# Banded attention: filler matmuls on the Tensor engine before the probability transposes, with a zeroed operand and a reordered pair of waits

A Trainium2 kernel in raw Bass, reviewed for correctness before it was run.

## The reference

~~~python
import numpy as np
import jax
import jax.numpy as jnp
def _softmax(x, axis=-1):
    return jax.nn.softmax(x, axis=axis)
def _gelu(x):
    return jax.nn.gelu(x, approximate=True)
def _silu(x):
    return jax.nn.silu(x)
def _sigmoid(x):
    return jax.nn.sigmoid(x)
def _layernorm(x, axis=-1, eps=1e-05):
    m = jnp.mean(x, axis=axis, keepdims=True)
    v = jnp.var(x, axis=axis, keepdims=True)
    return (x - m) / jnp.sqrt(v + eps)
def _scatter_add(tgt, idx, src, axis=0):
    return tgt.at[idx].add(src)
def _segment_sum(src, seg, n):
    return jax.ops.segment_sum(src, seg, n)
kernel_name = 'mk_hybrid_d1_jaxref_r8_0e3858'
def setup_inputs(seed: int=0):
    np.random.seed(seed)
    _w = jnp.asarray
    def _L0_attn_a_setup():
        import jax, jax.numpy as jnp
        import numpy as np
        EMBED_DIM = 128
        NUM_HEADS = 16
        HEAD_DIM = EMBED_DIM // NUM_HEADS
        CHUNK_SIZE = 10
        LEFT_CONTEXT = 25
        RIGHT_CONTEXT = 0
        NEG_INF = -1e+30
        def chunk_attention_mask(seq_len: int) -> jnp.ndarray:
            i = jnp.arange(seq_len)[:, None]
            j = jnp.arange(seq_len)[None, :]
            chunk_start = i // CHUNK_SIZE * CHUNK_SIZE
            chunk_end = jnp.minimum(chunk_start + CHUNK_SIZE, seq_len)
            in_chunk = (j >= chunk_start) & (j < chunk_end)
            in_left = (j >= i - LEFT_CONTEXT) & (j < chunk_start)
            in_right = (j >= chunk_end) & (j < jnp.minimum(seq_len, i + RIGHT_CONTEXT + 1))
            allowed = in_chunk | in_left | in_right
            return jnp.where(allowed, 0.0, NEG_INF).astype(jnp.float32)
        key = jax.random.key(seed)
        ks = jax.random.split(key, 9)
        B, S, E = (2, 256, EMBED_DIM)
        s = 1.0 / np.sqrt(E)
        return {'hidden_states': jax.random.normal(ks[0], (B, S, E), jnp.float32), 'Wq': jax.random.normal(ks[1], (E, E), jnp.float32) * s, 'bq': jax.random.normal(ks[2], (E,), jnp.float32) * 0.02, 'Wk': jax.random.normal(ks[3], (E, E), jnp.float32) * s, 'bk': jax.random.normal(ks[4], (E,), jnp.float32) * 0.02, 'Wv': jax.random.normal(ks[5], (E, E), jnp.float32) * s, 'bv': jax.random.normal(ks[6], (E,), jnp.float32) * 0.02, 'Wo': jax.random.normal(ks[7], (E, E), jnp.float32) * s, 'bo': jax.random.normal(ks[8], (E,), jnp.float32) * 0.02}
    _L0_attn_a_in = _L0_attn_a_setup()
    def _L0_attn_b_setup():
        import jax, jax.numpy as jnp
        import numpy as np
        N_HEADS = 16
        key = jax.random.key(seed)
        ks = jax.random.split(key, 9)
        B, S, E = (2, 256, 128)
        s = 1.0 / np.sqrt(E)
        return {'x': jax.random.normal(ks[0], (B, S, E), jnp.float32), 'Wq': jax.random.normal(ks[1], (E, E), jnp.float32) * s, 'bq': jax.random.normal(ks[2], (E,), jnp.float32) * 0.01, 'Wk': jax.random.normal(ks[3], (E, E), jnp.float32) * s, 'bk': jax.random.normal(ks[4], (E,), jnp.float32) * 0.01, 'Wv': jax.random.normal(ks[5], (E, E), jnp.float32) * s, 'bv': jax.random.normal(ks[6], (E,), jnp.float32) * 0.01, 'Wo': jax.random.normal(ks[7], (E, E), jnp.float32) * s, 'bo': jax.random.normal(ks[8], (E,), jnp.float32) * 0.01}
    _L0_attn_b_in = _L0_attn_b_setup()
    def _L0_ffn_setup():
        import jax, jax.numpy as jnp
        import numpy as np
        N_EXPERTS = 32
        TOP_K = 8
        N_GROUP = 4
        TOPK_GROUP = 2
        ROUTED_SCALING = 2.5
        def _gate(x, gate_w, gate_bias):
            T, E = (x.shape[0], gate_w.shape[0])
            logits = jnp.einsum('th,eh->te', x, gate_w)
            scores = jax.nn.sigmoid(logits)
            scores_choice = scores + gate_bias[None, :]
            grp = scores_choice.reshape(T, N_GROUP, E // N_GROUP)
            top2, _ = jax.lax.top_k(grp, 2)
            group_scores = top2.sum(-1)
            _, grp_idx = jax.lax.top_k(group_scores, TOPK_GROUP)
            group_mask = jax.nn.one_hot(grp_idx, N_GROUP, dtype=scores.dtype).sum(1)
            expert_mask = jnp.repeat(group_mask, E // N_GROUP, axis=1)
            masked = jnp.where(expert_mask > 0, scores_choice, 0.0)
            _, topk_idx = jax.lax.top_k(masked, TOP_K)
            topk_w = jnp.take_along_axis(scores, topk_idx, axis=1)
            topk_w = topk_w / (topk_w.sum(-1, keepdims=True) + 1e-20)
            topk_w = topk_w * ROUTED_SCALING
            return (topk_idx, topk_w)
        def _mlp(x, wg, wu, wd):
            return jnp.einsum('...i,hi->...h', jax.nn.silu(jnp.einsum('...h,ih->...i', x, wg)) * jnp.einsum('...h,ih->...i', x, wu), wd)
        key = jax.random.key(seed)
        ks = jax.random.split(key, 9)
        B, S, H, I = (2, 64, 128, 64)
        w = 0.02
        return {'hidden_states': jax.random.normal(ks[0], (B, S, H), jnp.float32), 'gate_w': jax.random.normal(ks[1], (N_EXPERTS, H), jnp.float32) * w, 'gate_bias': jax.random.normal(ks[2], (N_EXPERTS,), jnp.float32) * w, 'expert_gate': jax.random.normal(ks[3], (N_EXPERTS, I, H), jnp.float32) * w, 'expert_up': jax.random.normal(ks[4], (N_EXPERTS, I, H), jnp.float32) * w, 'expert_down': jax.random.normal(ks[5], (N_EXPERTS, H, I), jnp.float32) * w, 'shared_gate': jax.random.normal(ks[6], (2 * I, H), jnp.float32) * w, 'shared_up': jax.random.normal(ks[7], (2 * I, H), jnp.float32) * w, 'shared_down': jax.random.normal(ks[8], (H, 2 * I), jnp.float32) * w}
    _L0_ffn_in = _L0_ffn_setup()
    _d = {'L0_attn_a_hidden_states': _L0_attn_a_in['hidden_states'], 'L0_attn_a_Wq': _L0_attn_a_in['Wq'], 'L0_attn_a_bq': _L0_attn_a_in['bq'], 'L0_attn_a_Wk': _L0_attn_a_in['Wk'], 'L0_attn_a_bk': _L0_attn_a_in['bk'], 'L0_attn_a_Wv': _L0_attn_a_in['Wv'], 'L0_attn_a_bv': _L0_attn_a_in['bv'], 'L0_attn_a_Wo': _L0_attn_a_in['Wo'], 'L0_attn_a_bo': _L0_attn_a_in['bo'], 'L0_attn_b_Wq': _L0_attn_b_in['Wq'], 'L0_attn_b_bq': _L0_attn_b_in['bq'], 'L0_attn_b_Wk': _L0_attn_b_in['Wk'], 'L0_attn_b_bk': _L0_attn_b_in['bk'], 'L0_attn_b_Wv': _L0_attn_b_in['Wv'], 'L0_attn_b_bv': _L0_attn_b_in['bv'], 'L0_attn_b_Wo': _L0_attn_b_in['Wo'], 'L0_attn_b_bo': _L0_attn_b_in['bo'], 'L0_ffn_gate_w': _L0_ffn_in['gate_w'], 'L0_ffn_gate_bias': _L0_ffn_in['gate_bias'], 'L0_ffn_expert_gate': _L0_ffn_in['expert_gate'], 'L0_ffn_expert_up': _L0_ffn_in['expert_up'], 'L0_ffn_expert_down': _L0_ffn_in['expert_down'], 'L0_ffn_shared_gate': _L0_ffn_in['shared_gate'], 'L0_ffn_shared_up': _L0_ffn_in['shared_up'], 'L0_ffn_shared_down': _L0_ffn_in['shared_down']}
    _x0 = _d['L0_attn_a_hidden_states']
    _d['L0_attn_a_hidden_states'] = jax.random.normal(jax.random.fold_in(jax.random.key(seed), 1), (4, 1024, 128), dtype=_x0.dtype)
    del _x0
    return _d
def reference(L0_attn_a_hidden_states, L0_attn_a_Wq, L0_attn_a_bq, L0_attn_a_Wk, L0_attn_a_bk, L0_attn_a_Wv, L0_attn_a_bv, L0_attn_a_Wo, L0_attn_a_bo, L0_attn_b_Wq, L0_attn_b_bq, L0_attn_b_Wk, L0_attn_b_bk, L0_attn_b_Wv, L0_attn_b_bv, L0_attn_b_Wo, L0_attn_b_bo, L0_ffn_gate_w, L0_ffn_gate_bias, L0_ffn_expert_gate, L0_ffn_expert_up, L0_ffn_expert_down, L0_ffn_shared_gate, L0_ffn_shared_up, L0_ffn_shared_down):
    def _L0_attn_a_ref(hidden_states, Wq, bq, Wk, bk, Wv, bv, Wo, bo):
        import jax, jax.numpy as jnp
        import numpy as np
        EMBED_DIM = 128
        NUM_HEADS = 16
        HEAD_DIM = EMBED_DIM // NUM_HEADS
        CHUNK_SIZE = 10
        LEFT_CONTEXT = 25
        RIGHT_CONTEXT = 0
        NEG_INF = -1e+30
        def chunk_attention_mask(seq_len: int) -> jnp.ndarray:
            i = jnp.arange(seq_len)[:, None]
            j = jnp.arange(seq_len)[None, :]
            chunk_start = i // CHUNK_SIZE * CHUNK_SIZE
            chunk_end = jnp.minimum(chunk_start + CHUNK_SIZE, seq_len)
            in_chunk = (j >= chunk_start) & (j < chunk_end)
            in_left = (j >= i - LEFT_CONTEXT) & (j < chunk_start)
            in_right = (j >= chunk_end) & (j < jnp.minimum(seq_len, i + RIGHT_CONTEXT + 1))
            allowed = in_chunk | in_left | in_right
            return jnp.where(allowed, 0.0, NEG_INF).astype(jnp.float32)
        B, S, E = hidden_states.shape
        H, D = (NUM_HEADS, HEAD_DIM)
        scaling = D ** (-0.5)
        def proj(x, W, b):
            y = jnp.einsum('bse,fe->bsf', x, W) + b
            return y.reshape(B, S, H, D).transpose(0, 2, 1, 3)
        q = proj(hidden_states, Wq, bq) * scaling
        k = proj(hidden_states, Wk, bk)
        v = proj(hidden_states, Wv, bv)
        scores = jnp.einsum('bhsd,bhtd->bhst', q, k)
        scores = scores + chunk_attention_mask(S)[None, None]
        probs = jax.nn.softmax(scores, axis=-1)
        out = jnp.einsum('bhst,bhtd->bhsd', probs, v)
        out = out.transpose(0, 2, 1, 3).reshape(B, S, E)
        out = jnp.einsum('bse,fe->bsf', out, Wo) + bo
        return out
    def _L0_attn_b_ref(x, Wq, bq, Wk, bk, Wv, bv, Wo, bo):
        import jax, jax.numpy as jnp
        import numpy as np
        N_HEADS = 16
        B, S, E = x.shape
        H = N_HEADS
        D = E // H
        q = (x @ Wq.T + bq).reshape(B, S, H, D)
        k = (x @ Wk.T + bk).reshape(B, S, H, D)
        v = (x @ Wv.T + bv).reshape(B, S, H, D)
        scores = jnp.einsum('bqnd,bknd->bnqk', q, k) / jnp.sqrt(jnp.float32(D))
        attn = jax.nn.softmax(scores, axis=1)
        out = jnp.einsum('bnqk,bknd->bnqd', attn, v)
        out = out.transpose(0, 2, 1, 3).reshape(B, S, E)
        return out @ Wo.T + bo
    def _L0_ffn_ref(hidden_states, gate_w, gate_bias, expert_gate, expert_up, expert_down, shared_gate, shared_up, shared_down):
        import jax, jax.numpy as jnp
        import numpy as np
        N_EXPERTS = 32
        TOP_K = 8
        N_GROUP = 4
        TOPK_GROUP = 2
        ROUTED_SCALING = 2.5
        def _gate(x, gate_w, gate_bias):
            T, E = (x.shape[0], gate_w.shape[0])
            logits = jnp.einsum('th,eh->te', x, gate_w)
            scores = jax.nn.sigmoid(logits)
            scores_choice = scores + gate_bias[None, :]
            grp = scores_choice.reshape(T, N_GROUP, E // N_GROUP)
            top2, _ = jax.lax.top_k(grp, 2)
            group_scores = top2.sum(-1)
            _, grp_idx = jax.lax.top_k(group_scores, TOPK_GROUP)
            group_mask = jax.nn.one_hot(grp_idx, N_GROUP, dtype=scores.dtype).sum(1)
            expert_mask = jnp.repeat(group_mask, E // N_GROUP, axis=1)
            masked = jnp.where(expert_mask > 0, scores_choice, 0.0)
            _, topk_idx = jax.lax.top_k(masked, TOP_K)
            topk_w = jnp.take_along_axis(scores, topk_idx, axis=1)
            topk_w = topk_w / (topk_w.sum(-1, keepdims=True) + 1e-20)
            topk_w = topk_w * ROUTED_SCALING
            return (topk_idx, topk_w)
        def _mlp(x, wg, wu, wd):
            return jnp.einsum('...i,hi->...h', jax.nn.silu(jnp.einsum('...h,ih->...i', x, wg)) * jnp.einsum('...h,ih->...i', x, wu), wd)
        orig_shape = hidden_states.shape
        H = orig_shape[-1]
        residuals = hidden_states
        x = hidden_states.reshape(-1, H)
        topk_idx, topk_w = _gate(x, gate_w, gate_bias)
        g = jnp.einsum('th,eih->eti', x, expert_gate)
        u = jnp.einsum('th,eih->eti', x, expert_up)
        outs = jnp.einsum('eti,ehi->eth', jax.nn.silu(g) * u, expert_down)
        outs_t = jnp.transpose(outs, (1, 0, 2))
        gathered = jnp.take_along_axis(outs_t, topk_idx[:, :, None], axis=1)
        final = (gathered * topk_w[:, :, None]).sum(1)
        shared = _mlp(residuals, shared_gate, shared_up, shared_down)
        return final.reshape(orig_shape) + shared
    x = L0_attn_a_hidden_states
    x = x + _L0_attn_a_ref(_layernorm(x, axis=-1), L0_attn_a_Wq, L0_attn_a_bq, L0_attn_a_Wk, L0_attn_a_bk, L0_attn_a_Wv, L0_attn_a_bv, L0_attn_a_Wo, L0_attn_a_bo)
    x = x + _L0_ffn_ref(_layernorm(x, axis=-1), L0_ffn_gate_w, L0_ffn_gate_bias, L0_ffn_expert_gate, L0_ffn_expert_up, L0_ffn_expert_down, L0_ffn_shared_gate, L0_ffn_shared_up, L0_ffn_shared_down)
    x = x + _L0_attn_b_ref(_layernorm(x, axis=-1), L0_attn_b_Wq, L0_attn_b_bq, L0_attn_b_Wk, L0_attn_b_bk, L0_attn_b_Wv, L0_attn_b_bv, L0_attn_b_Wo, L0_attn_b_bo)
    x = x + _L0_ffn_ref(_layernorm(x, axis=-1), L0_ffn_gate_w, L0_ffn_gate_bias, L0_ffn_expert_gate, L0_ffn_expert_up, L0_ffn_expert_down, L0_ffn_shared_gate, L0_ffn_shared_up, L0_ffn_shared_down)
    return x
_drawn_inputs = setup_inputs
def setup_inputs(seed=0):
    import zlib
    import numpy as np
    out = dict(_drawn_inputs(seed))
    spreads = {}
    factors = {'L0_attn_a_bq': 3.86,
     'L0_attn_a_bk': 64.0,
     'L0_attn_b_bq': 6.746,
     'L0_attn_b_bk': 6.889,
     'L0_attn_b_bo': 21.548,
     'L0_ffn_gate_w': 8.0,
     'L0_ffn_gate_bias': 8.0,
     'L0_ffn_expert_gate': 8.0,
     'L0_ffn_expert_up': 8.0,
     'L0_ffn_expert_down': 8.0,
     'L0_ffn_shared_gate': 7.723,
     'L0_ffn_shared_up': 7.866,
     'L0_ffn_shared_down': 7.821}
    for name, (base, spread) in spreads.items():
        noise = np.random.default_rng([zlib.crc32(name.encode()), seed]).standard_normal(out[name].shape)
        drawn = base * np.exp(spread * noise) if base else spread * noise
        out[name] = jnp.asarray(drawn.astype(out[name].dtype))
    for name, factor in factors.items():
        out[name] = (out[name] * factor).astype(out[name].dtype)
    return out
~~~

## The kernel before

This version passed the check below.

Parts that the change does not touch are left out, as marked.

~~~python
from contextlib import ExitStack
import numpy as np
import concourse.bass as bass
from concourse import mybir
F32 = mybir.dt.float32
F16 = mybir.dt.float16
BF16 = mybir.dt.bfloat16
ALU = mybir.AluOpType
ACT = mybir.ActivationFunctionType
AX = mybir.AxisListType
P = 128
B, S, E = 4, 1024, 128
T = B * S
NT = T // P
BT = S // P
NH, D = 16, 8
NG, GH = 4, 4
BLK = 512
NBLK = T // BLK
TB = BLK // P
SCALE = float(D) ** -0.5
EPS = 1e-5
CHUNK, LEFT = 10, 25
QT = 100
KW = QT + LEFT
NQT = -(-S // QT)
QPAD = NQT * QT
KPAD = QPAD + LEFT
HH = NH // 2
VA = D + 1
QS = 64
VSLOT = 32
NEXP, INTER = 32, 64
NPAIR = NEXP // 2
EGRP, EPG = 4, 8
TOPG = 2
ROUTED = 2.5
BIG = 1e30
WSCALE = 16.0
ASCALE = 4.0
NU = NPAIR + 1
ONE = 1
# ... lines 43 to 51 left out
class Mem:
# ... lines 53 to 58 left out
    def sb(self, name, shape, dt=F32):
        return self.ctx.enter_context(self.nc.sbuf_tensor(f"{self.stage}_{name}", shape, dt))
    def ps(self, name, shape, dt=F32):
        return self.ctx.enter_context(self.nc.psum_tensor(f"{self.stage}_{name}", shape, dt))
    def sem(self, name, by=None, credits=0):
        s = self.ctx.enter_context(self.nc.semaphore(f"{self.stage}_{name}"))
# ... lines 65 to 67 left out
    def start(self, eng, name):
        for s, by, credits in self.sems:
            if by == name:
                eng.sem_inc(s, ONE + credits)
def product(pe, out, w, i, hi, lo, start=True, stop=True):
    pe.matmul(out, w[:, i, 0, :], hi, start=start, stop=False)
    pe.matmul(out, w[:, i, 0, :], lo, start=False, stop=False)
# ... lines 75 to 115 left out
def layernorm_transposed(nc, stage, c, x, xnT, pad=0, scores=None):
    with Mem(nc, stage) as m:
# ... lines 118 to 122 left out
        xs = m.sb("xs", [P, 2, BLK])
        turned = m.ps("turned", [P, 2, BLK])
        logits = m.ps("logits", [P, 2, BLK])
        chain, var_ready, std_ready = m.sem("chain", "dve"), m.sem("var_ready", "dve"), m.sem("std_ready", "act")
# ... lines 127 to 131 left out
        def _(dve):
            m.start(dve, "dve")
            L = Chain(dve, chain).link
# ... lines 135 to 138 left out
                last = dve.bn_aggr(mv[:, t, :], stats[:, t, :])
            L(last)
            dve.tensor_scalar(std[:, :], mv[:, :, 1], EPS, None, ALU.add).then_inc(var_ready, 1)
            dve.wait_ge(std_ready, ONE + 1)
            L(dve.reciprocal(rstd[:, :], std[:, :]))
            def normalise(k, u):
                dve.wait_ge(turned_ready, ONE + k)
                for j in range(TB):
                    t = k * TB + j
                    last = dve.tensor_scalar(xn[:, u, j, :], tile_at(x, t), tile_at(mv, t)[:, 0:1], rstd[:, bass.ds(t, 1)], ALU.subtract, ALU.mult)
                last.then_inc(xn_ready, 1)
            def low_part(k, u):
                dve.wait_ge(high_ready, ONE + k + 1)
                at = bass.ds(k * BLK + pad, BLK)
                dve.tensor_tensor(xnT[:, 1, at], turned[:, u, :], xnT[:, 0, at],
                                  ALU.subtract).then_inc(low_ready, 1)
            def pair_of(k, last):
                for u in range(2):
                    if not (last and u == 1):
                        normalise(k + (u + 1), (u + 1) % 2)
                    low_part(k + u, u)
            normalise(0, 0)
            with dve.Fori(0, NBLK // 2 - 1) as pair:
                pair_of(pair * 2, False)
            pair_of(NBLK - 2, True)
        @block.tensor
        def _(pe):
            m.start(pe, "pe")
            def logits_of(k, u):
                pe.wait_ge(xs_ready, ONE + k + 2)
                pe.wait_ge(logits_read, ONE + k)
                for j in range(TB):
                    last = pe.matmul(logits[:, u, j * NEXP:(j + 1) * NEXP], xs[:, u, j * P:(j + 1) * P],
                                     c["gate_w"][:, :], start=(j == 0), stop=True, skip_group_check=True)
                last.then_inc(logits_ready, 1)
            def pair_of(k, first):
                for u in range(2):
                    pe.wait_ge(xn_ready, ONE + k + u + 1)
                    pe.wait_ge(low_ready, ONE + k + u)
                    for j in range(TB):
                        last = pe.transpose(turned[:, u, j * P:(j + 1) * P], xn[:, u, j, :], c["ident"][:, :])
                    last.then_inc(turned_ready, 1)
                    if scores is not None and not (first and u == 0):
                        logits_of(k + (u - 1), 1 - u)
            pair_of(0, True)
            with pe.Fori(1, NBLK // 2) as pair:
                pair_of(pair * 2, False)
            if scores is not None:
                logits_of(NBLK - 1, 1)
        @block.scalar
        def _(act):
            m.start(act, "act")
            act.wait_ge(var_ready, ONE + 1)
            act.activation(std[:, :], std[:, :], ACT.Sqrt).then_inc(std_ready, 1)
            if scores is not None:
                act.preload_act_table_set("sigmoid_and_others")
            def score_of(k, u):
                act.wait_ge(logits_ready, ONE + k + 1)
                act.activation(scores[:, bass.ds(k * TB, TB), :], logits[:, u, 0:TB * NEXP].rearrange("p (t e) -> p t e", t=TB),
                               ACT.Sigmoid).then_inc(logits_read, 1)
            def pair_of(k, first):
                for u in range(2):
                    act.wait_ge(turned_ready, ONE + k + u + 2)
                    if scores is not None:
                        act.activation(xs[:, u, :], turned[:, u, :], ACT.Copy).then_inc(xs_ready, 1)
                    act.activation(xnT[:, 0, bass.ds(k * BLK + (u * BLK + pad), BLK)], turned[:, u, :], ACT.Copy).then_inc(high_ready, 1)
                    if scores is not None and not (first and u == 0):
                        score_of(k + (u - 1), 1 - u)
            pair_of(0, True)
            with act.Fori(1, NBLK // 2) as pair:
                pair_of(pair * 2, False)
            if scores is not None:
                score_of(NBLK - 1, 1)
class Projections:
    UNITS = 2 * NG * (S // BLK)
    QUNITS = UNITS // 2
    RING = 4
    ON_ACT = 2
    def __init__(self, m, c, att, xnT, by_head, pads, hcols, gcols, banks):
        self.c, self.att, self.xnT, self.banks = c, att, xnT, banks
        self.pad, self.hpad, self.gpad = pads
        self.by_head = "qk".index(by_head)
        self.low_rows = [c["low_q"], c["low_k"]]
        self.high = m.sb("high", [P, self.RING, BLK], F16)
        self.parts = m.sb("parts", [P, 2, BLK], F16)
        self.HB = m.sb("HB", [P, NH, hcols], F16)
        self.GR = m.sb("GR", [P, NG, gcols], F16)
        self.proj_ready, self.high_ready = m.sem("proj_ready", "pe"), m.sem("high_ready", "act")
        self.parts_done, self.parts_ready, self.heads_done = m.sem("parts_done", "dve"), m.sem("parts_ready", "dve"), m.sem("heads_done", "act", 2)
    def unit(self, u):
        g, h = divmod(u // 2, S // BLK)
        return u % 2, g, h
    def clear_pads(self, pool, sem):
        n = 0
        for t, lo, hi in ((self.xnT, 0, self.pad), (self.xnT, self.pad + T, self.xnT.shape[2]), (self.HB, 0, self.hpad),
                          (self.HB, self.hpad + S, self.HB.shape[2]), (self.GR, 0, self.gpad), (self.GR, self.gpad + S, self.GR.shape[2])):
            if hi > lo:
                pool.memset(t[:, :, lo:hi], 0.0).then_inc(sem, 1)
                n += 1
        return n
    def on_pe(self, pe, b):
        for u in range(self.UNITS):
            kind, g, h = self.unit(u)
            at = bass.ds(b * S + (self.pad + h * BLK), BLK)
            bank = self.banks[u % self.RING]
            if u >= self.RING:
                pe.wait_ge(self.parts_done, ONE + b * self.UNITS + u - self.RING + 1)
            weight = (kind ^ self.by_head) * NG + g
            product(pe, bank, self.c[self.att + "parts"], weight, self.xnT[:, 0, at], self.xnT[:, 1, at], stop=False)
            pe.matmul(bank, self.c["bias_parts"][:, "ab".index(self.att[0]), weight, :], self.c["ones2"][:, :],
                      start=False, stop=True).then_inc(self.proj_ready, 1)
    def values_on_pe(self, pe, b, starts, rows, ready):
        w = self.c[self.att + "parts"]
        for i, start in enumerate(starts):
            bank, j = self.banks[i // TB], i % TB
            if j == 0:
                pe.wait_ge(self.parts_done, ONE + (b + 1) * self.UNITS - self.RING + i // TB + 1)
            at = bass.ds(b * S + start, rows)
            out = bank[0:rows, j * P:(j + 1) * P]
            pe.matmul(out, self.xnT[:, 0, at], w[:, 2 * NG, 0, :], start=(j == 0), stop=False, skip_group_check=True)
            pe.matmul(out, self.xnT[:, 0, at], w[:, 2 * NG, 1, :], start=False, stop=False, skip_group_check=True)
            last = pe.matmul(out, self.xnT[:, 1, at], w[:, 2 * NG, 0, :], start=False, stop=True, skip_group_check=True)
            if j == TB - 1 or i == len(starts) - 1:
                last.then_inc(ready, 1)
    def on_act(self, act, b):
        for u in range(self.UNITS):
            kind, g, h = self.unit(u)
            act.wait_ge(self.proj_ready, ONE + b * self.UNITS + u + 1)
            if u >= self.RING:
                act.wait_ge(self.parts_done, ONE + b * self.UNITS + u - self.RING + 1)
            act.activation(self.high[:, u % self.RING, :], self.banks[u % self.RING], ACT.Copy).then_inc(self.high_ready, 1)
            if kind == 1:
                act.wait_ge(self.parts_ready, ONE + b * self.QUNITS + u // 2 + 1)
                for n4 in range(self.ON_ACT):
                    last = act.activation(self.HB[:, GH * g + n4, self.hpad + h * BLK:self.hpad + (h + 1) * BLK], self.parts[:, u // 2 % 2, :],
                                          ACT.Copy, scale=self.c["head_rows"][:, n4:n4 + 1])
                last.then_inc(self.heads_done, 1)
    def on_dve(self, dve, b):
        for u in range(self.UNITS):
            kind, g, h = self.unit(u)
            high, whole = self.high[:, u % self.RING, :], self.banks[u % self.RING]
            dve.wait_ge(self.high_ready, ONE + b * self.UNITS + u + 1)
            if kind == 0:
                dve.wait_ge(self.parts_done, ONE + b * self.UNITS + u)
                dve.wait_ge(self.heads_done, ONE + b * self.QUNITS + u // 2)
                buf = u // 2 % 2
                ch = Chain(dve, self.parts_ready, b * self.QUNITS + u // 2)
                ch.link(dve.scalar_tensor_tensor(self.parts[:, buf, :], high, self.low_rows[self.by_head][:, 0:1], whole, ALU.mult, ALU.add))
                for n4 in range(self.ON_ACT, GH):
                    last = dve.tensor_scalar(self.HB[:, GH * g + n4, self.hpad + h * BLK:self.hpad + (h + 1) * BLK], self.parts[:, buf, :],
                                             self.c["head_rows"][:, n4:n4 + 1], None, ALU.mult)
            else:
                last = dve.scalar_tensor_tensor(self.GR[:, g, self.gpad + h * BLK:self.gpad + (h + 1) * BLK],
                                                high, self.low_rows[1 - self.by_head][:, 0:1], whole, ALU.mult, ALU.add)
            last.then_inc(self.parts_done, 1)
def project_out(pe, c, att, out, attT, n):
    for j in range(TB):
        o = out[:, j * P:(j + 1) * P]
        pe.matmul(o, attT[:, (n * TB + j) * P:(n * TB + j + 1) * P], c[att + "WoT"][:, :], start=(j == 0), stop=False, skip_group_check=True)
        last = pe.matmul(o, c["ones"][0:1, :], c[att + "bo"][0:1, :], start=False, stop=True, skip_group_check=True)
    return last
def banded_attention(nc, c, x, xnT):
    NSTEP = 2 * NQT
    FRONT = NSTEP + 1
    NVG = -(-NQT // TB)
    with Mem(nc, "band") as m:
        score = m.ps("score", [P, 2, 2, BLK])
        turned = m.ps("turned", [P, 2, BLK])
        outp = m.ps("outp", [P, BLK])
        outT = m.ps("outT", [P, BLK])
        pr = Projections(m, c, "a_", xnT, "k", (LEFT, LEFT, 0), KPAD + QT, QPAD + QT, [score[:, u // 2, u % 2, :] for u in range(4)])
        vw = m.sb("vw", [P, NQT * NH, VA])
        shift = m.sb("shift", [P, 2, HH], BF16)
        prob = m.sb("prob", [P, 2, HH, KW])
        probT = m.sb("probT", [P, 2, HH, QT])
        rden = m.sb("rden", [P, NH])
        on = m.sb("on", [P, NH, D])
        attT = m.sb("attT", [P, QPAD])
        cleared, v_ready, v_done = m.sem("cleared", "pool"), m.sem("v_ready", "pe"), m.sem("v_done", "dve")
        score_ready, shift_ready, shifted = m.sem("score_ready", "pe"), m.sem("shift_ready", "dve"), m.sem("shifted", "pe")
        prob_ready, turned_ready = m.sem("prob_ready", "act"), m.sem("turned_ready", "pe", 1)
        probT_ready, half_done = m.sem("probT_ready", "dve"), m.sem("half_done", "pe", 1)
        on_ready, onT_ready, attT_ready = m.sem("on_ready", "dve"), m.sem("onT_ready", "pe"), m.sem("attT_ready", "act")
        proj_ready, added, chain, passed = m.sem("proj_o_ready", "pe"), m.sem("added", "dve"), m.sem("chain", "dve"), m.sem("pe_passed")
        block = m.ctx.enter_context(nc.Block())
        NCLEAR = 6
        @block.gpsimd
        def _(pool):
            m.start(pool, "pool")
            n = pr.clear_pads(pool, cleared)
            pool.memset(vw[:, :, D:VA], 1.0).then_inc(cleared, 1)
            assert n + 1 == NCLEAR
        @block.tensor
        def _(pe):
            m.start(pe, "pe")
            pe.wait_ge(cleared, ONE + NCLEAR)
            def scores_of(t, h):
                for k in range(2):
                    g = 2 * h + k
                    pe.matmul(score[0:QT, h, k, 0:GH * KW].rearrange("p (a w) -> p a w", a=GH), pr.GR[:, g, bass.ds(t * QT, QT)],
                              pr.HB[:, g * GH:(g + 1) * GH, bass.ds(t * QT, KW)], start=True, stop=False, skip_group_check=True)
                for k in range(2):
                    last = pe.matmul(score[0:QT, h, k, 0:GH * KW].rearrange("p (a w) -> p a w", a=GH), c["identb"][0:QT, 0:QT],
                                     tile_at(c["band"], t)[0:QT, :][:, None, :].broadcast_to([QT, GH, KW]),
                                     start=False, stop=False, skip_group_check=True)
                last.then_inc(score_ready, 1)
            def take_maximum(b, t, h):
                pe.wait_ge(shift_ready, ONE + b * FRONT + t * 2 + (h + 1))
                for k in range(2):
                    last = pe.matmul(score[0:QT, h, k, 0:GH * KW].rearrange("p (a w) -> p a w", a=GH), c["identb"][0:QT, 0:QT],
                                     shift[0:QT, h, k * GH:(k + 1) * GH][:, :, None].broadcast_to([QT, GH, KW]),
                                     start=False, stop=True, skip_group_check=True)
                last.then_inc(shifted, 1)
            def turn(step, h):
                pe.wait_ge(prob_ready, ONE + step + 1)
                pe.wait_ge(probT_ready, ONE + step)
                for j in range(HH):
                    last = pe.transpose(turned[0:KW, j // GH, (j % GH) * QT:(j % GH + 1) * QT],
                                        prob[0:QT, h, j, :], c["ident"][0:QT, 0:QT])
                last.then_inc(turned_ready, 1)
            def attend(step, tile, t, h):
                pe.wait_ge(probT_ready, ONE + step + 1)
                if h == 0:
                    pe.wait_ge(on_ready, ONE + tile)
                for j in range(HH):
                    n = HH * h + j
                    last = pe.matmul(outp[0:QT, n * VA:(n + 1) * VA], probT[0:KW, h, j, :], tile_at(vw, t * NH + n)[0:KW, :],
                                     start=(n == 0), stop=True, skip_group_check=True)
                last.then_inc(half_done, 1)
            def turn_output(tile):
                pe.wait_ge(on_ready, ONE + tile + 1)
                pe.wait_ge(attT_ready, ONE + tile)
                pe.transpose(outT[:, 0:QT], on[0:QT, :, :].rearrange("p n d -> p (n d)"),
                             c["ident"][0:QT, 0:QT]).then_inc(onT_ready, 1)
            def tile_of(b, t, first):
                step, tile = b * NSTEP + t * 2, b * NQT + t
                pe.wait_ge(prob_ready, ONE + step)
                scores_of(t, 1)
                take_maximum(b, t, 0)
                if not first:
                    turn(step - 1, 1)
                    attend(step - 2, tile - 1, t - 1, 0)
                pe.wait_ge(prob_ready, ONE + step + 1)
                scores_of(t + 1, 0)
                take_maximum(b, t, 1)
                turn(step, 0)
                if not first:
                    attend(step - 1, tile - 1, t - 1, 1)
                    turn_output(tile - 1)
            with pe.Fori(0, B) as b:
                pe.wait_ge(shift_ready, ONE + b * FRONT)
                pr.on_pe(pe, b)
                pr.values_on_pe(pe, b, [w * QT for w in range(NQT)], KW, v_ready)
                pe.wait_ge(pr.parts_done, ONE + (b + 1) * pr.UNITS)
                pe.wait_ge(pr.heads_done, ONE + (b + 1) * pr.QUNITS + 2)
                pe.wait_ge(v_done, ONE + (b + 1) * NVG)
                pe.wait_ge(added, ONE + b * 2)
                scores_of(0, 0)
                tile_of(b, 0, True)
                with pe.Fori(1, NQT) as t:
                    tile_of(b, t, False)
                end, last_tile = (b + 1) * NSTEP, (b + 1) * NQT - 1
                turn(end - 1, 1)
                attend(end - 2, last_tile, NQT - 1, 0)
                attend(end - 1, last_tile, NQT - 1, 1)
                turn_output(last_tile)
                pe.wait_ge(attT_ready, ONE + (b + 1) * NQT)
                for n, o in enumerate((outp, outT)):
                    project_out(pe, c, "a_", o, attT, n).then_inc(proj_ready, 1)
        @block.scalar
        def _(act):
            m.start(act, "act")
            def exponentials(step, h):
                act.wait_ge(shifted, ONE + step + 1)
                act.wait_ge(turned_ready, ONE + step)
                act.activation(prob[0:QT, h, :, :].rearrange("p (k a) w -> p k (a w)", k=2),
                               score[0:QT, h, :, 0:GH * KW], ACT.Exp, scale=SCALE / ASCALE ** 2).then_inc(prob_ready, 1)
            def copy_output(tile, t):
                act.wait_ge(onT_ready, ONE + tile + 1)
                act.activation(attT[:, bass.ds(t * QT, QT)], outT[:, 0:QT], ACT.Copy).then_inc(attT_ready, 1)
            with act.Fori(0, B) as b:
                pr.on_act(act, b)
                for h in range(2):
                    exponentials(b * NSTEP + h, h)
                act.wait_ge(proj_ready, ONE + b * 2)
                with act.Fori(1, NQT) as t:
                    for h in range(2):
                        exponentials(b * NSTEP + t * 2 + h, h)
                    copy_output(b * NQT + t - 1, t - 1)
                copy_output((b + 1) * NQT - 1, NQT - 1)
        @block.vector
        def _(dve):
            m.start(dve, "dve")
            def largest(b, front, h):
                dve.wait_ge(score_ready, ONE + front + 1)
                dve.wait_ge(shift_ready, ONE + front)
                dve.tensor_reduce(shift[0:QT, h, :].rearrange("p (k a) -> p k a", k=2),
                                  score[0:QT, h, :, 0:GH * KW].rearrange("p k (a w) -> p k a w", a=GH),
                                  AX.X, ALU.max, negate=True).then_inc(shift_ready, 1)
            def copy_turned(step, h):
                dve.wait_ge(turned_ready, ONE + step + 2)
                dve.wait_ge(half_done, ONE + step)
                dve.tensor_copy(probT[0:KW, h, :, :].rearrange("p (k a) q -> p k (a q)", k=2),
                                turned[0:KW, :, 0:GH * QT]).then_inc(probT_ready, 1)
            def divide(tile):
                dve.wait_ge(half_done, ONE + 2 * tile + 3)
                dve.wait_ge(on_ready, ONE + tile)
                o = outp[0:QT, 0:NH * VA].rearrange("p (n v) -> p n v", v=VA)
                ch = Chain(dve, chain, tile)
                ch.link(dve.reciprocal(rden[0:QT, :], o[:, :, D]))
                dve.wait_ge(onT_ready, ONE + tile)
                dve.tensor_tensor(on[0:QT, :, :], o[:, :, 0:D], rden[0:QT, :][:, :, None].broadcast_to([QT, NH, D]),
                                  ALU.mult).then_inc(on_ready, 1)
            def tile_of(b, t, first):
                step, tile, front = b * NSTEP + t * 2, b * NQT + t, b * FRONT + t * 2
                largest(b, front + 1, 1)
                if not first:
                    copy_turned(step - 1, 1)
                largest(b, front + 2, 0)
                copy_turned(step, 0)
                if not first:
                    divide(tile - 1)
            with dve.Fori(0, B) as b:
                dve.wait_ge(onT_ready, ONE + b * NQT)
                pr.on_dve(dve, b)
                for g in range(NVG):
                    n = min(TB, NQT - g * TB)
                    dve.wait_ge(v_ready, ONE + b * NVG + g + 1)
                    for j in range(n):
                        w = g * TB + j
                        last = dve.scalar_tensor_tensor(
                            vw[0:KW, w * NH:(w + 1) * NH, 0:D], pr.banks[g][0:KW, j * E:(j + 1) * E].rearrange("p (n d) -> p n d", n=NH),
                            1 / ASCALE, c["a_bv"][0:KW, :].rearrange("p (n d) -> p n d", n=NH), ALU.mult, ALU.add)
                    last.then_inc(v_done, 1)
                largest(b, b * FRONT, 0)
                tile_of(b, 0, True)
                with dve.Fori(1, NQT) as t:
                    tile_of(b, t, False)
                copy_turned((b + 1) * NSTEP - 1, 1)
                divide((b + 1) * NQT - 1)
                for n, o in enumerate((outp, outT)):
                    dve.wait_ge(proj_ready, ONE + b * 2 + n + 1)
                    xt = x[:, bass.ds(b * BT + n * TB, TB), :]
                    dve.tensor_tensor(xt, xt, o[:, :].rearrange("p (t e) -> p t e", t=TB), ALU.add).then_inc(added, 1)
def head_softmax_attention(nc, c, x, xnT):
    NQ = S // P
    UB = NQ * BT
    FRONT = 2 * UB + 1
    NVG = BT // TB
    LAG, RING = 2, 4
    ON_DVE = 14
    with Mem(nc, "head") as m:
        score = m.ps("score", [P, 2, 2, BLK])
        den = m.ps("den", [P, 2, BLK])
        outp = m.ps("outp", [P, BLK])
        spare = m.ps("spare", [P, BLK])
        pr = Projections(m, c, "b_", xnT, "q", (0, 0, 0), S + P, S, [score[:, u // 2, u % 2, :] for u in range(4)])
        vs = m.sb("vs", [P, BT, (NH + 1) * VSLOT])
        shift = m.sb("shift", [P, 2, QS], BF16)
        ex = m.sb("ex", [P, RING, NH, P])
        half = m.sb("half", [P, 2, NH // 2, P])
        recip = m.sb("recip", [P, 2, P])
        lnd = m.sb("lnd", [P, P])
        outT = m.sb("outT", [P, S])
        cleared, v_ready, v_done = m.sem("cleared", "pool"), m.sem("v_ready", "pe"), m.sem("v_done", "dve")
        score_ready, shift_ready, shifted = m.sem("score_ready", "pe"), m.sem("shift_ready", "dve"), m.sem("shifted", "pe")
        ex_ready, den_ready = m.sem("ex_ready", "act"), m.sem("den_ready", "pe", 1)
        quarter_ready, rest_ready = m.sem("quarter_ready", "pool"), m.sem("rest_ready", "pool", 1)
        recip_ready, prob_ready = m.sem("recip_ready", "act", 1), m.sem("prob_ready", "dve", 1)
        av_done, outT_ready = m.sem("av_done", "pe", RING - 1), m.sem("outT_ready", "act")
        proj_ready, added = m.sem("proj_o_ready", "pe"), m.sem("added", "dve")
        vs_cleared = m.sem("vs_cleared", "dve")
        act_chain, pool_chain = m.sem("act_chain", "act"), m.sem("pool_chain", "pool")
        block = m.ctx.enter_context(nc.Block())
        NCLEAR = 1
        @block.gpsimd
        def _(pool):
            m.start(pool, "pool")
            n = pr.clear_pads(pool, cleared)
            assert n == NCLEAR
            def sum_heads(unit, kt):
                e, hf = ex[:, kt % RING, :, :], half[:, kt % 2, :, :]
                ch = Chain(pool, pool_chain, unit)
                pool.wait_ge(ex_ready, ONE + 2 * unit + 2)
                pool.wait_ge(den_ready, ONE + unit)
                ch.link(pool.tensor_tensor(hf, e[:, 0:8, :], e[:, 8:16, :], ALU.add))
                pool.tensor_tensor(hf[:, 0:4, :], hf[:, 0:4, :], hf[:, 4:8, :], ALU.add).then_inc(quarter_ready, 1)
            def weigh_rest(unit, kt):
                pool.wait_ge(recip_ready, ONE + unit + 2)
                e = ex[:, kt % RING, ON_DVE:, :]
                pool.tensor_tensor(e, e, recip[:, kt % 2, :][:, None, :].broadcast_to([P, NH - ON_DVE, P]),
                                   ALU.mult).then_inc(rest_ready, 1)
            def chunk_of(b, q, first):
                for kt in range(BT):
                    unit = b * UB + q * BT + kt
                    sum_heads(unit, kt)
                    if not (first and kt < LAG):
                        weigh_rest(unit - LAG, (kt - LAG) % BT)
            with pool.Fori(0, B) as b:
                chunk_of(b, 0, True)
                with pool.Fori(1, NQ) as q:
                    chunk_of(b, q, False)
                for kt in range(BT - LAG, BT):
                    weigh_rest(b * UB + (UB - BT + kt), kt)
        @block.tensor
        def _(pe):
            m.start(pe, "pe")
            pe.wait_ge(cleared, ONE + NCLEAR)
            def scores_of(q, s):
                kt, h = divmod(s % (2 * BT), 2)
                cols = q * P + (s // (2 * BT)) * P + h * QS
                for g in range(NG):
                    last = pe.matmul(score[:, s % 2, g // 2, (g % 2) * GH * QS:(g % 2 + 1) * GH * QS].rearrange("p (a w) -> p a w", a=GH),
                                     pr.GR[:, g, kt * P:(kt + 1) * P], pr.HB[:, g * GH:(g + 1) * GH, bass.ds(cols, QS)],
                                     start=(g % 2 == 0), stop=False, skip_group_check=True)
                last.then_inc(score_ready, 1)
            def attend(unit, chunk, kt):
# ... lines 556 to 559 left out
                for n in range(NH):
                    g, n4 = divmod(n, GH)
                    at = n * VSLOT + VSLOT - D - n4 * D
                    last = pe.matmul(outp[g * 32:(g + 1) * 32, 0:P], vs[:, kt, at:at + 32], ex[:, kt % RING, n, :],
                                     start=(kt == 0 and n4 == 0), stop=(kt == BT - 1 and n4 == GH - 1), skip_group_check=True)
                last.then_inc(av_done, 1)
            def denominator_of(unit, kt):
# ... lines 567 to 571 left out
            def chunk_of(b, q, first):
                for s in range(2 * BT):
# ... lines 574 to 578 left out
                    for k in range(2):
                        last = pe.matmul(score[:, s % 2, k, :].rearrange("p (a w) -> p a w", a=NH // 2), c["identb"][:, :],
                                         shift[:, s % 2, :][:, None, :].broadcast_to([P, NH // 2, QS]),
                                         start=False, stop=True, skip_group_check=True)
                    last.then_inc(shifted, 1)
                    if s % 2 == 0 and not (first and kt < LAG):
# ... lines 585 to 588 left out
            with pe.Fori(0, B) as b:
# ... lines 590 to 596 left out
                scores_of(0, 0)
                chunk_of(b, 0, True)
                with pe.Fori(1, NQ) as q:
                    chunk_of(b, q, False)
# ... lines 601 to 608 left out
        def _(act):
# ... lines 610 to 636 left out
            with act.Fori(0, B) as b:
                pr.on_act(act, b)
                act.wait_ge(proj_ready, ONE + b * 2)
                chunk_of(b, 0, True)
                with act.Fori(1, NQ) as q:
                    chunk_of(b, q, False)
# ... lines 643 to 648 left out
        def _(dve):
# ... lines 650 to 652 left out
            def largest(front, s):
                dve.wait_ge(score_ready, ONE + front + 1)
                dve.wait_ge(shift_ready, ONE + front)
                dve.tensor_reduce(shift[:, s % 2, :], score[:, s % 2, :, :].rearrange("p k (a w) -> p w k a", a=NH // 2),
                                  AX.XY, ALU.max, negate=True).then_inc(shift_ready, 1)
            def weigh(unit, kt):
                dve.wait_ge(recip_ready, ONE + unit + 2)
# ... lines 660 to 667 left out
            with dve.Fori(0, B) as b:
# ... lines 669 to 678 left out
                largest(b * FRONT, 0)
                chunk_of(b, 0, True)
                with dve.Fori(1, NQ) as q:
                    chunk_of(b, q, False)
# ... lines 683 to 688 left out
def route(nc, stage, c, sc, wT):
    with Mem(nc, stage) as m:
# ... lines 691 to 702 left out
        def _(dve):
            m.start(dve, "dve")
            L = Chain(dve, chain).link
# ... lines 706 to 756 left out
        def _(pe):
            m.start(pe, "pe")
            pe.wait_ge(w3_ready, ONE + 1)
            with pe.Fori(0, NBLK // 2) as pair:
                k = pair * 2
                for u in range(2):
                    pe.wait_ge(pt_read, ONE + k + u)
                    for j in range(TB):
                        last = pe.matmul(pt[0:3 * NEXP, u, j * P:(j + 1) * P], tile_at(w3, k * TB + (u * TB + j)), c["identb"][:, :],
                                         start=(j == 0), stop=True, skip_group_check=True)
                    last.then_inc(pt_ready, 1)
        @block.scalar
# ... lines 769 to 775 left out
def experts(nc, stage, c, x, xnT, wT):
    UNITS = 2 * NU
    with Mem(nc, stage) as m:
# ... lines 779 to 789 left out
        def _(pe):
            m.start(pe, "pe")
            def gate_and_up(k, unit, g):
# ... lines 793 to 797 left out
                if i < NPAIR:
                    last = pe.matmul(wide[:, g % 2, :], c["pair_rows"][0:3 * NEXP, i, :], wT[0:3 * NEXP, at], start=True, stop=True)
                last.then_inc(up_ready, 1)
            def down_of(k, unit, g):
# ... lines 802 to 881 left out
SHAPES = {
    "ident": ([P, P], F32), "identb": ([P, P], BF16), "ones": ([1, P], F32), "ones2": ([2, BLK], F16), "bias_rows": ([2, 1], F32),
    "band": ([QT, NQT + 1, KW], BF16), "pair_rows": ([3 * NEXP, NPAIR, P], BF16),
    "low_q": ([P, 1], F32), "low_k": ([P, 1], F32), "head_rows": ([P, GH], F32), "lower": ([P, EGRP * EGRP], F32),
# ... lines 886 to 889 left out
WEIGHTS = {
# ... lines 891 to 896 left out
ROWS = ("gate_bias", "a_bv", "b_bv")
def build(nc, drams, x_dram, out):
    with ExitStack() as ctx:
        c = {n: ctx.enter_context(nc.sbuf_tensor(f"c_{n}", s, dt)) for n, (s, dt) in SHAPES.items()}
        x = ctx.enter_context(nc.sbuf_tensor("x_tokens", [P, NT, E], F32))
# ... lines 902 to 905 left out
        for n in WEIGHTS:
            c[n] = ctx.enter_context(nc.sbuf_tensor(f"c_{n}", [P, WEIGHTS[n][0], 2, P], F16))
        c["bias_parts"] = ctx.enter_context(nc.sbuf_tensor("c_bias_parts", [2, 2, 2 * NG, P], F16))
# ... lines 909 to 928 left out
def constants(bf16):
    k = {}
    k["ident"] = np.eye(P, dtype=np.float32)
    k["identb"] = np.eye(P, dtype=np.float32).astype(bf16)
    k["ones"] = np.ones((1, P), np.float32)
    k["ones2"] = np.ones((2, BLK), np.float16)
# ... lines 935 to 962 left out
def kernel(**inputs):
# ... lines 964 to 988 left out
    for n in d:
        v = np.ascontiguousarray(d[n])
        arrays["in_" + n] = v
        drams[n] = nc.dram_tensor("in_" + n, v.shape, mybir.dt.from_np(v.dtype), kind="ExternalInput").ap()
    arrays["in_x"] = x
    x_dram = nc.dram_tensor("in_x", x.shape, F32, kind="ExternalInput").ap()
    out = nc.dram_tensor("out_x", x.shape, F32, kind="ExternalOutput").ap()
# ... lines 996 to 999 left out
~~~

## The change

The Tensor engine idles in the banded attention while ScalarE computes the exponentials, which lets its clock gate fall back to half rate. The change fills that wait with five bf16 matmuls of the identity against a zeroed tile `warm`, written into the `turned` bank that the following transposes overwrite. `turn` now waits first for the bank to be free (`probT_ready`), runs the filler, and only then waits for the probabilities (`prob_ready`). GpSimd zeroes the new operand once, under the existing `cleared` count.

~~~diff
--- before.py
+++ after.py
@@ -300,8 +300,9 @@
 def banded_attention(nc, c, x, xnT):
     NSTEP = 2 * NQT
     FRONT = NSTEP + 1
     NVG = -(-NQT // TB)
+    WAIT_PROB = 5
     with Mem(nc, "band") as m:
         score = m.ps("score", [P, 2, 2, BLK])
         turned = m.ps("turned", [P, 2, BLK])
         outp = m.ps("outp", [P, BLK])
@@ -313,22 +314,24 @@
         probT = m.sb("probT", [P, 2, HH, QT])
         rden = m.sb("rden", [P, NH])
         on = m.sb("on", [P, NH, D])
         attT = m.sb("attT", [P, QPAD])
+        warm = m.sb("warm", [P, 2 * P], BF16)
         cleared, v_ready, v_done = m.sem("cleared", "pool"), m.sem("v_ready", "pe"), m.sem("v_done", "dve")
         score_ready, shift_ready, shifted = m.sem("score_ready", "pe"), m.sem("shift_ready", "dve"), m.sem("shifted", "pe")
         prob_ready, turned_ready = m.sem("prob_ready", "act"), m.sem("turned_ready", "pe", 1)
         probT_ready, half_done = m.sem("probT_ready", "dve"), m.sem("half_done", "pe", 1)
         on_ready, onT_ready, attT_ready = m.sem("on_ready", "dve"), m.sem("onT_ready", "pe"), m.sem("attT_ready", "act")
         proj_ready, added, chain, passed = m.sem("proj_o_ready", "pe"), m.sem("added", "dve"), m.sem("chain", "dve"), m.sem("pe_passed")
         block = m.ctx.enter_context(nc.Block())
-        NCLEAR = 6
+        NCLEAR = 7
         @block.gpsimd
         def _(pool):
             m.start(pool, "pool")
             n = pr.clear_pads(pool, cleared)
             pool.memset(vw[:, :, D:VA], 1.0).then_inc(cleared, 1)
-            assert n + 1 == NCLEAR
+            pool.memset(warm[:, :], 0.0).then_inc(cleared, 1)
+            assert n + 2 == NCLEAR
         @block.tensor
         def _(pe):
             m.start(pe, "pe")
             pe.wait_ge(cleared, ONE + NCLEAR)
@@ -341,18 +344,22 @@
                     last = pe.matmul(score[0:QT, h, k, 0:GH * KW].rearrange("p (a w) -> p a w", a=GH), c["identb"][0:QT, 0:QT],
                                      tile_at(c["band"], t)[0:QT, :][:, None, :].broadcast_to([QT, GH, KW]),
                                      start=False, stop=False, skip_group_check=True)
                 last.then_inc(score_ready, 1)
+            def keep_clock(n):
+                for _ in range(n):
+                    pe.matmul(turned[:, 0, 0:2 * P], c["identb"][:, :], warm[:, :], start=True, stop=True, skip_group_check=True)
             def take_maximum(b, t, h):
                 pe.wait_ge(shift_ready, ONE + b * FRONT + t * 2 + (h + 1))
                 for k in range(2):
                     last = pe.matmul(score[0:QT, h, k, 0:GH * KW].rearrange("p (a w) -> p a w", a=GH), c["identb"][0:QT, 0:QT],
                                      shift[0:QT, h, k * GH:(k + 1) * GH][:, :, None].broadcast_to([QT, GH, KW]),
                                      start=False, stop=True, skip_group_check=True)
                 last.then_inc(shifted, 1)
             def turn(step, h):
+                pe.wait_ge(probT_ready, ONE + step)
+                keep_clock(WAIT_PROB)
                 pe.wait_ge(prob_ready, ONE + step + 1)
-                pe.wait_ge(probT_ready, ONE + step)
                 for j in range(HH):
                     last = pe.transpose(turned[0:KW, j // GH, (j % GH) * QT:(j % GH + 1) * QT],
                                         prob[0:QT, h, j, :], c["ident"][0:QT, 0:QT])
                 last.then_inc(turned_ready, 1)
~~~

## The check

The check is the build for the chip, then a run in the instruction-level simulator with its race detector on. The run must end, and the outputs must be finite and agree with the reference within bounds. The ways it can end:

A. it passes
B. a data race: two accesses to the same memory (SBUF, PSUM or DRAM) that nothing orders, a PSUM bank conflict among them
C. a semaphore race: a wait that different increments can meet, or an increment or clear that is not ordered with a wait and can change what the wait sees
D. deadlock or hang: instructions wait on each other for ever, whether the build finds the cycle, the simulator stops, or the run times out
E. NaN or inf turns up in an output or on the way
F. wrong values: finite, but they differ from the reference by more than the check allows
G. a read of memory that was never written or still holds another tile's data, or an access out of bounds
H. the build refuses the kernel: no space, an operand or instruction that the hardware rules do not allow, or a check of the builder such as low-precision accumulation
I. the chip stops the program with an error

## The review, before the run

**Filler against the reader of `turned` (highest risk).** `keep_clock` writes `turned[:, 0, 0:2 * P]`. The only reader in this stage is `copy_turned` on VectorE, which reads both banks.
- `copy_turned(s)` raises `probT_ready` to `ONE + s + 1` on completion.
- `turn(step, h)` now begins with `pe.wait_ge(probT_ready, ONE + step)`, so copies 0 to step-1 have finished before the first filler matmul.
- The swap of the two waits is what makes this safe. In the old order the filler would have had to run after `prob_ready` and before the bank was known to be free.
- At step 0 the value `ONE` suffices, because nothing has read the bank yet. At a new batch, step is `b * NSTEP`, so the last copy of the previous batch is covered.
- ScalarE does not touch `turned` here, so there is no second party for a bank collision.

**Filler against the transposes.** Both are TensorE writes, in program order. The Trainium skill's PSUM page says matmuls start and complete in program order, so the transposes land last.
- They cover columns 0 to 399 of each bank on partitions 0 to 124, exactly what `copy_turned` reads. Filler zeros survive only on partitions 125 to 127, which nobody reads.
- The five filler matmuls overwrite one another unread. The kernel already stacks unsynchronised TensorE writes on one region: `scores_of` adds the band onto its fresh scores with no semaphore between. This same-engine overwrite deserves the least trust, since a stricter race detector could object to it.

**Written-bits and groups.** Each filler is `start=True, stop=True`, so it leaves no open group. The transposes already had to overwrite the previous step's data in the old version, so a set bit does not make them accumulate. Even an accumulation onto the filler would add zero. No other accumulation lives in those banks: `score` takes four, `turned` two, `outp` and `outT` one each, eight in all.

**Operand initialisation.** `warm` is zeroed in full with `.then_inc(cleared, 1)`.
- `clear_pads` gives five clears: two for `xnT`, two for `HB`, and one for `GR`, whose left pad is 0.
- The ones column of `vw` and `warm` make seven. `NCLEAR = 7`, the assertion says `n + 2`, and TensorE waits for `ONE + NCLEAR` before anything else.
- `c["identb"]` is a [128, 128] constant. `route` already uses it whole.

**Deadlock.** The same two waits with the same thresholds remain, one after the other on one engine, with only matmuls between.
- `probT_ready >= ONE + step` needs `copy_turned(step-1)`. That needs `turned_ready >= ONE + step + 1`, which with its credit of 1 means turns 0 to step-1.
- It also needs `half_done >= ONE + step - 1`, which with its credit means attends through step-3.
- All of these are issued earlier on TensorE, in the first tile, the loop body and the tail. The filler increments nothing, so no count shifts.

**Other buffers.** `prob` reuse still hangs on `turned_ready`, raised by the last transpose. `probT` reuse still hangs on `half_done`. Both are unchanged. The first write to `turned` is now earlier, but TensorE has by then passed `parts_done`, `heads_done` and `v_done` for the batch, so VectorE and ScalarE are well inside this stage.

**Shapes and space.** Stationary is bf16 [128, 128], moving is bf16 [128, 256], output is 256 fp32 columns, which is 1 KiB inside one 2 KiB bank. `warm` costs 512 bytes per partition. The stage's local tiles come to roughly 80 KiB, below the roughly 115 KiB of the head-softmax stage that already fits.

**Numerics.** Identity times zero is finite and is overwritten before any read. No value on the data path changes.

**Run length.** 88 turns of five matmuls add 440 instructions, too few to time out.

Chances: A 92%, B 3%, C 1%, D 1%, E 0.5%, F 1%, G 0.5%, H 1%, I 0%.

Forecast: A

## The result

The version passed the check.

## An earlier try

An earlier version of this change failed with a data race:

~~~text
PsumBankConflict: PSUM bank conflict (core 0): PE WRITE(band_outT) and the earlier Activation READ(band_outT) both use PSUM bank 7, partitions 0-31, and nothing orders them: the earlier instruction is Activation instruction #64 and engine PE is only synchronized with Activation instructions through #63. Two engines may not access one 2048-byte PSUM bank within the same 32-partition quadrant at the same time, reads included and whether or not their bytes overlap (here partitions 0-127 on Activation and 0-127 on PE): the bank is one single-ported RAM per partition and the hardware does not arbitrate. On trn2 the NEFF runs to completion and NRT reports TRAINIUM_NC_ERROR_TYPE_PSUM_COLLISION (NRT_EXEC_COMPLETED_WITH_ERR, code 1004), a colliding read can return corrupted data and a colliding Activation or DVE write is mostly dropped; measured for every pairing of a PE write, an Activation read or write and a DVE read or write in one block, clean across quadrants and across banks. Order the two with a semaphore wait, or put them on different banks. (neuron-cc's scheduler fences such pairs, in a pass concourse does not run; Tile serializes the accesses to each PSUM bank.)
[cut]
~~~

From that version to this one:

~~~diff
--- before.py
+++ after.py
@@ -295,19 +295,19 @@
     for j in range(TB):
         o = out[:, j * P:(j + 1) * P]
         pe.matmul(o, attT[:, (n * TB + j) * P:(n * TB + j + 1) * P], c[att + "WoT"][:, :], start=(j == 0), stop=False, skip_group_check=True)
         last = pe.matmul(o, c["ones"][0:1, :], c[att + "bo"][0:1, :], start=False, stop=True, skip_group_check=True)
     return last
 def banded_attention(nc, c, x, xnT):
     NSTEP = 2 * NQT
     FRONT = NSTEP + 1
     NVG = -(-NQT // TB)
-    WAIT_SHIFT, WAIT_PROB = 3, 5
+    WAIT_PROB = 5
     with Mem(nc, "band") as m:
         score = m.ps("score", [P, 2, 2, BLK])
         turned = m.ps("turned", [P, 2, BLK])
         outp = m.ps("outp", [P, BLK])
         outT = m.ps("outT", [P, BLK])
         pr = Projections(m, c, "a_", xnT, "k", (LEFT, LEFT, 0), KPAD + QT, QPAD + QT, [score[:, u // 2, u % 2, :] for u in range(4)])
         vw = m.sb("vw", [P, NQT * NH, VA])
         shift = m.sb("shift", [P, 2, HH], BF16)
         prob = m.sb("prob", [P, 2, HH, KW])
@@ -341,31 +341,30 @@
                     pe.matmul(score[0:QT, h, k, 0:GH * KW].rearrange("p (a w) -> p a w", a=GH), pr.GR[:, g, bass.ds(t * QT, QT)],
                               pr.HB[:, g * GH:(g + 1) * GH, bass.ds(t * QT, KW)], start=True, stop=False, skip_group_check=True)
                 for k in range(2):
                     last = pe.matmul(score[0:QT, h, k, 0:GH * KW].rearrange("p (a w) -> p a w", a=GH), c["identb"][0:QT, 0:QT],
                                      tile_at(c["band"], t)[0:QT, :][:, None, :].broadcast_to([QT, GH, KW]),
                                      start=False, stop=False, skip_group_check=True)
                 last.then_inc(score_ready, 1)
             def keep_clock(n):
                 for _ in range(n):
-                    pe.matmul(outT[:, 2 * P:], c["identb"][:, :], warm[:, :], start=True, stop=True, skip_group_check=True)
+                    pe.matmul(turned[:, 0, 0:2 * P], c["identb"][:, :], warm[:, :], start=True, stop=True, skip_group_check=True)
             def take_maximum(b, t, h):
-                keep_clock(WAIT_SHIFT)
                 pe.wait_ge(shift_ready, ONE + b * FRONT + t * 2 + (h + 1))
                 for k in range(2):
                     last = pe.matmul(score[0:QT, h, k, 0:GH * KW].rearrange("p (a w) -> p a w", a=GH), c["identb"][0:QT, 0:QT],
                                      shift[0:QT, h, k * GH:(k + 1) * GH][:, :, None].broadcast_to([QT, GH, KW]),
                                      start=False, stop=True, skip_group_check=True)
                 last.then_inc(shifted, 1)
             def turn(step, h):
+                pe.wait_ge(probT_ready, ONE + step)
                 keep_clock(WAIT_PROB)
                 pe.wait_ge(prob_ready, ONE + step + 1)
-                pe.wait_ge(probT_ready, ONE + step)
                 for j in range(HH):
                     last = pe.transpose(turned[0:KW, j // GH, (j % GH) * QT:(j % GH + 1) * QT],
                                         prob[0:QT, h, j, :], c["ident"][0:QT, 0:QT])
                 last.then_inc(turned_ready, 1)
             def attend(step, tile, t, h):
                 pe.wait_ge(probT_ready, ONE + step + 1)
                 if h == 0:
                     pe.wait_ge(on_ready, ONE + tile)
                 for j in range(HH):
~~~

## Which parts matter

Each of these was run through the same check:

- the change without its part at lines 330 to 330 (from `assert n + 1 == NCLEAR`) of the kernel before: was refused by the build ("AssertionError:  /   line 930, in build: attention("att_a", banded_attention, LEFT, T - S + (NQT - 1) * QT + KW) /   line 929, in attention: body(nc, c, x, xnT)")
- the change without its part at lines 353 to 354 (from `pe.wait_ge(prob_ready, ONE + step + 1)`) of the kernel before: passed the check

## Why

The version passed, so the task is to show what keeps each risky access ordered.

**Filler against VectorE's read of `turned`.** The other engine that touches `turned` in this stage is VectorE, in `copy_turned`. It reads `turned[0:KW, :, 0:GH * QT]` and raises `probT_ready` when it completes.
- `turn(step, h)` now opens with `pe.wait_ge(probT_ready, ONE + step)`, so copies 0 to step-1 are over before `keep_clock(WAIT_PROB)` writes.
- The next copy waits for `turned_ready` at `ONE + step + 2`. With the credit of 1, that is reached only when the last transpose of this turn is done, and the filler raises nothing. VectorE is therefore out of the bank for the whole of the filler and the transposes.

**What the earlier try decides.** There the filler wrote `outT[:, 2 * P:]`, and the check reported a PSUM bank conflict in bank 7 between a PE write and an Activation read.
- `copy_output` reads `outT[:, 0:QT]`, columns 0 to 99. The filler wrote columns 256 to 511. The tool says bytes need not overlap, because two engines may not be in one bank and quadrant at once.
- The fillers stood at the head of `take_maximum` and `turn` with no wait on `attT_ready` of their own. In the main loop that wait sits only in `turn_output`.
- This version drops the filler in `take_maximum`, moves the other to `turned`, and puts the wait that frees `turned` ahead of it.

**The slip closest to hand.** Calling the filler between the two waits in their old order would have left it behind `prob_ready` alone.
- `exponentials(step)` waits for `turned_ready` at `ONE + step`, which covers turns 0 to step-2. It says nothing about `copy_turned(step-1)`.
- The filler could then meet that copy's read in the same bank. This placement was not run.
- A call after both waits would be ordered, but would no longer use the time spent waiting for the exponentials. This was not run either.

**The run without lines 353 to 354.** Taking that part out restores the two old waits and also removes the only call of `keep_clock`. The run passed, but no filler was issued. It shows that the zeroed tile and the new count are harmless; it does not test whether the order of the waits is needed.

**The operand and its count.** `clear_pads` issues five memsets, the ones column of `vw` is the sixth, and `warm` is the seventh. TensorE waits for `ONE + NCLEAR` first. The run without the part at line 330 lost both the `warm` memset and the new assertion. The build stopped with an AssertionError, consistent with `n + 1` being 6 against `NCLEAR = 7`. With the memset added but `NCLEAR = 6` and the old assertion `n + 1` both kept, the build's assertion would hold and the wait could pass without the last memset; not run.

**Values.** The transposes follow on the same engine and overwrite every column that `copy_turned` reads. Identity times zero is finite.

**No deadlock.** `copy_turned(step-1)` needs turns to step-1 and attends to step-3, all issued earlier on TensorE. `exponentials(step)` needs turns to step-2 and a `take_maximum` issued earlier. Neither needs the turn that is waiting.

**Not settled.** No run shows whether the filler keeps the clock up or saves time, and none isolates the wait order with the filler present.

## On a chip

The TensorE page of the Trainium skill says that the clock gate follows activity in a free-running window of about 3.4 µs; whether five zero-operand matmuls per turn keep it at full rate, and whether that pays, is shown nowhere above. The order against VectorE rests on `probT_ready` and `turned_ready` in the code, and nothing shown gives a reason for it to differ on a chip.

## The review in hindsight

The forecast was right. The step that decided it was tying the filler to the reader of its bank: "`turn(step, h)` now begins with `pe.wait_ge(probT_ready, ONE + step)`, so copies 0 to step-1 have finished before the first filler matmul." The earlier try failed for want of just such a wait on the bank it had chosen.

One sentence overstates. "In the old order the filler would have had to run after `prob_ready` and before the bank was known to be free" is not so: it could have stood after both waits, ordered against VectorE, at the price of not filling the wait for the exponentials (not run). The swap lets the filler run during the wait for the exponentials; what makes it safe is that the `probT_ready` wait precedes it.

The place named for least trust, TensorE overwriting its own results, was accepted by the check. The review had already cited `scores_of` as a precedent. The cross-engine order on the bank was the more delicate point, as the failure on `outT` shows, and the review did rank that first.

## What to carry to other kernels

When filler or warm-up matmuls are added, treat their output as a real PSUM write: list every engine that reads or writes the bank and find the wait, ahead of the filler, that ends the last such access, and the wait that keeps the next such access behind the filler. Unused columns do not make a bank free; the earlier try wrote columns that the conflicting read did not touch and still conflicted, and the PSUM page of the Trainium skill gives the rule per bank and 32-partition quadrant. When a run with a part left out passes, check what else went with that part: here it removed the filler call too, so it says nothing about the order of the waits.
